# A change to a kernel

A Trainium2 kernel in Tile for eight cores. Each change is traced through the code before it is run; then its result is given, and at the end why.

## The inputs

From the reference program:

~~~python
kernel_name = 'mk_xattn_seq_d1_seqx_r4_086c36'
~~~

The reference program's inputs, by name, type and shape, before any split over the cores:

~~~text
x: bfloat16 [8, 256, 256]
ctx_1024: bfloat16 [8, 77, 256]
L0_xattn_wq: bfloat16 [256, 256]
L0_xattn_bq: bfloat16 [256]
L0_xattn_wk: bfloat16 [256, 256]
L0_xattn_bk: bfloat16 [256]
L0_xattn_wv: bfloat16 [256, 256]
L0_xattn_bv: bfloat16 [256]
L0_xattn_wo: bfloat16 [256, 256]
L0_xattn_bo: bfloat16 [256]
L0_xattn_ln1_g: bfloat16 [256]
L0_xattn_ln1_b: bfloat16 [256]
L0_xattn_ln2_g: bfloat16 [256]
L0_xattn_ln2_b: bfloat16 [256]
L0_xattn_w1: bfloat16 [256, 1024]
L0_xattn_b1: bfloat16 [1024]
L0_xattn_w2: bfloat16 [1024, 256]
L0_xattn_b2: bfloat16 [256]
~~~

## The kernel

This version passes the check below.

~~~python
import concourse.bass as bass
import concourse.tile as tile
from concourse import mybir
from concourse.kernels.custom_comms.operand import get_peer_info
from concourse.libnrt import ArmIdentity
from concourse.masks import make_identity
BF = mybir.dt.bfloat16
F32 = mybir.dt.float32
ALU = mybir.AluOpType
ACTF = mybir.ActivationFunctionType
AX = mybir.AxisListType
ET = mybir.EngineType
POOL = mybir.EngineType.Pool
NODE = 128
SK = 77
KA = 64
KB = SK - KA
RB = 8 * KB
HD = 16
E = 256
EPS = 1e-5
P = 128
WARM = 16
def input_shard_spec():
    batch = ("core_a", "core_b", "hbm")
    return {"x": (batch, None, None), "ctx_1024": (batch, None, None)}
def kernel(tc: tile.TileContext, ins: dict, outs: list) -> None:
    nc = tc.nc
    out = outs[0]
    w = {k.replace("L0_xattn_", ""): v for k, v in ins.items()}
    V, A, G, T, S = nc.vector, nc.scalar, nc.gpsimd, nc.tensor, nc.sync
    with (
        tc.sbuf_pool(name="sb", bufs=1) as sb,
        tc.psum_pool(name="ps", bufs=1) as ps,
    ):
        recv = [sb.tile([P, 8, E], BF, name=f"recv{h}") for h in range(2)]
        x = [sb.tile([P, E], BF, name=f"x{h}") for h in range(2)]
        ctx = sb.tile([P, E], BF, name="ctx")
        wq = sb.tile([P, 2, E], BF, name="wq")
        wk = sb.tile([P, 2, E], BF, name="wk")
        wv = sb.tile([P, 2, E], BF, name="wv")
        wo = sb.tile([P, 2, E], BF, name="wo")
        w1 = sb.tile([P, 2, 4 * E], BF, name="w1")
        w1g = sb.tile([P, 2, 4 * E], BF, name="w1g")
        w2 = sb.tile([P, 8, E], BF, name="w2")
        col = {
            k: sb.tile([P, 2], BF, name=f"c_{k}") for k in ("ln1_g", "ln1_b", "bq", "bk", "bv", "ln2_g", "ln2_b")
        }
        b1r = sb.tile([P, 4 * E], BF, name="b1r")
        bor = sb.tile([P, 2, E], BF, name="bor")
        ones = sb.tile([P, P], BF, name="ones")
        ident = sb.tile([P, P], BF, name="ident")
        eps = sb.tile([P, 1], F32, name="eps")
        dmy = sb.tile([P, E], BF, name="dmy")
        mask8 = sb.tile([P, 8], BF, name="mask8")
        maskB = sb.tile([P, 8], F32, name="maskB")
        maskK = sb.tile([P, 8, KA], BF, name="maskK")
        selA = sb.tile([P, 8, KA], BF, name="selA")
        selB = sb.tile([P, 8, KB], BF, name="selB")
        vA = sb.tile([P, 16, HD + 1], BF, name="vA")
        vB = sb.tile([P, 16, HD + 1], BF, name="vB")
        def wview(a):
            return a[:, :].rearrange("(k p) n -> p k n", p=P)
        def cview(a):
            return a[:].rearrange("(m p) -> p m", p=P)
        def loadc(eng, k):
            eng.dma_start(out=col[k][:], in_=cview(w[k]))
        collective = tc.collective(
            replica_groups=[list(range(8))], shared_outs=[recv[0][:], recv[1][:]], sems=2
        )
        region = tc.manual_schedule(engines={ET.PE, ET.DVE, ET.Activation, ET.Pool, ET.SP})
        region.__enter__()
        S.dma_start(out=ctx[:SK], in_=w["ctx_1024"][0])
        S.dma_start(out=x[0][:], in_=w["x"][0, 0:P, :])
        S.dma_start(out=wk[:], in_=wview(w["wk"]))
        S.dma_start(out=wq[:], in_=wview(w["wq"]))
        S.dma_start(out=x[1][:], in_=w["x"][0, P : 2 * P, :])
        A.preload_act_table_set("natural_log_exp_and_others")
        loadc(A, "bk")
        loadc(A, "bq")
        loadc(G, "ln1_g")
        loadc(G, "ln1_b")
        V.memset(dmy[:], 0.0)
        V.memset(eps[:], EPS)
        mneg = [[sb.tile([P, P], BF, name=f"mneg{h}{m}") for m in range(2)] for h in range(2)]
        for h in range(2):
            for m in range(2):
                V.memset(mneg[h][m][:], 0.0)
        V.memset(ones[:], 1.0)
        V.memset(mask8[:], 1.0)
        V.memset(maskB[:], 1.0)
        V.memset(vA[:], 0.0)
        V.memset(vA[0:KA, 0:16:2, HD:], 1.0)
        V.memset(vA[KA:P, 1:16:2, HD:], 1.0)
        V.memset(b1r[:], 0.0)
        V.memset(bor[:], 0.0)
        def band(t, n):
            G.affine_select(
                out=t[:], in_=t[:], compare_op=ALU.is_ge, fill=0.0, base=0, pattern=[[-n, 8]], channel_multiplier=1
            )
            G.affine_select(
                out=t[:], in_=t[:], compare_op=ALU.is_ge, fill=0.0, base=n - 1, pattern=[[n, 8]], channel_multiplier=-1
            )
        band(mask8, HD)
        make_identity(nc, ident[:])
        band(maskB, KB)
        V.tensor_copy(maskK[:], mask8[:].unsqueeze(2).to_broadcast([P, 8, KA]))
        G.tensor_copy(selA[:], ident[:, :8].unsqueeze(2).to_broadcast([P, 8, KA]))
        G.tensor_copy(selB[:], ident[:, :8].unsqueeze(2).to_broadcast([P, 8, KB]))
        V.memset(recv[0][:, 1:8, :], 0.0)
        V.memset(recv[1][:, 1:8, :], 0.0)
        S.dma_start(out=wv[:], in_=wview(w["wv"]))
        S.dma_start(out=w1[:], in_=wview(w["w1"]))
        loadc(S, "ln2_g")
        S.dma_start(out=wo[:], in_=wview(w["wo"]))
        S.dma_start(out=bor[0:1, 0, :], in_=w["bo"][:].unsqueeze(0))
        loadc(S, "bv")
        loadc(S, "ln2_b")
        S.dma_start(out=b1r[0:1, :], in_=w["b1"][:].unsqueeze(0))
        S.dma_start(out=w2[:], in_=wview(w["w2"]))
        S.dma_start(out=bor[0:1, 1, :], in_=w["b2"][:].unsqueeze(0))
        cc = collective.__enter__()
        dps = ps.tile([P, E], F32, name="dps", tag="a1", bufs=1)
        for _ in range(WARM):
            T.matmul(dps[:], dmy[:, :P], dmy[:], start=True, stop=True)
        st = sb.tile([P, 3, nc.vector.BN_STATS_DIM], F32, name="st")
        mv = sb.tile([P, 3, 2], F32, name="mv")
        lv = sb.tile([P, 3], F32, name="lv")
        rstd = sb.tile([P, 3], F32, name="rstd")
        rows = [ctx[:SK], x[0][:], x[1][:]]
        hat = [sb.tile([P, E], BF, name=f"hat{i}") for i in range(3)]
        npart = [SK, P, P]
        tT = [sb.tile([P, 2, npart[i]], BF, name=f"tT{i}") for i in range(3)]
        def stats(i):
            n = npart[i]
            V.bn_stats(st[:n, i, :], rows[i])
            V.bn_aggr(mv[:n, i, :], st[:n, i, :])
            A.activation(lv[:n, i : i + 1], mv[:n, i, 1:2], ACTF.Ln, bias=eps[:n])
            A.activation(rstd[:n, i : i + 1], lv[:n, i : i + 1], ACTF.Exp, scale=-0.5)
        def norm(i):
            n = npart[i]
            V.tensor_scalar(
                hat[i][:n], rows[i], mv[:n, i, 0:1], rstd[:n, i : i + 1], ALU.subtract, ALU.mult
            )
        gf = sb.tile([P, 2], F32, name="gf")
        def flip(i, tag, bufs):
            n = npart[i]
            tp = ps.tile([P, 2, P], BF, name=f"tp{i}", tag=tag, bufs=bufs)
            for k in range(2):
                T.transpose(tp[:, k, :n], hat[i][:n, k * P : (k + 1) * P], ident[:n, :n])
            V.tensor_scalar(
                tT[i][:, 0, :], tp[:, 0, :n], col["ln1_g"][:, 0:1], col["ln1_b"][:, 0:1], ALU.mult, ALU.add
            )
            A.activation(
                tT[i][:, 1, :], tp[:, 1, :n], ACTF.Identity, scale=gf[:, 1:2], bias=col["ln1_b"][:, 1:2]
            )
        qT = [sb.tile([P, 2, P], BF, name=f"qT{h}") for h in range(2)]
        def project_q(h, tag, bufs):
            qps = ps.tile([P, 2, P], F32, name=f"qps{h}", tag=tag, bufs=bufs)
            for m in range(2):
                for k in range(2):
                    T.matmul(
                        qps[:, m, :], wq[:, k, m * P : (m + 1) * P], tT[1 + h][:, k, :], start=k == 0, stop=k == 1
                    )
            V.tensor_scalar(qT[h][:, 0, :], qps[:, 0, :], col["bq"][:, 0:1], None, ALU.add)
            A.activation(qT[h][:, 1, :], qps[:, 1, :], ACTF.Identity, bias=col["bq"][:, 1:2])
        stats(0)
        stats(1)
        norm(0)
        norm(1)
        V.tensor_copy(gf[:], col["ln1_g"][:])
        flip(0, "s", 2)
        flip(1, "t", 3)
        kps = ps.tile([P, 2, SK], F32, name="kps", tag="s", bufs=2)
        kT = sb.tile([P, 2, SK], BF, name="kT")
        kA = [sb.tile([P, 8, KA], BF, name=f"kA{m}") for m in range(2)]
        kB = [sb.tile([P, 8, KB], BF, name=f"kB{m}") for m in range(2)]
        for m in range(2):
            for k in range(2):
                T.matmul(kps[:, m, :], wk[:, k, m * P : (m + 1) * P], tT[0][:, k, :], start=k == 0, stop=k == 1)
            A.activation(kT[:, m, :], kps[:, m, :], ACTF.Identity, bias=col["bk"][:, m : m + 1])
        def spread(m, half):
            hh = slice(4 * half, 4 * half + 4)
            V.tensor_tensor(
                kA[m][:, hh, :],
                kT[:, m, :KA].unsqueeze(1).to_broadcast([P, 4, KA]),
                maskK[:, hh, :],
                ALU.mult,
            )
        def spread_b(m):
            V.tensor_tensor(
                kB[m][:],
                kT[:, m, KA:].unsqueeze(1).to_broadcast([P, 8, KB]),
                maskK[:, :, :KB],
                ALU.mult,
            )
        spread(0, 0)
        spread_b(0)
        project_q(0, "t", 3)
        spread(0, 1)
        mT = [[sb.tile([P, P], BF, name=f"mT{h}{m}") for m in range(2)] for h in range(2)]
        pA = [sb.tile([P, 2, 4, P], BF, name=f"pA{h}") for h in range(2)]
        pB = [sb.tile([P, 2, P], BF, name=f"pB{h}") for h in range(2)]
        sTm = {}
        sTb = {}
        cA = sb.tile([P, 2, 2, KA], BF, name="cA")
        cB = sb.tile([P, 2, 8, KB], BF, name="cB")
        G.tensor_copy(cA[:], tT[0][:, :, :KA].unsqueeze(2).to_broadcast([P, 2, 2, KA]))
        G.tensor_copy(cB[:], tT[0][:, :, KA:].unsqueeze(2).to_broadcast([P, 2, 8, KB]))
        def smax(h, m, half):
            hh = slice(4 * half, 4 * half + 4)
            s = ps.tile([P, 4, SK], F32, name="s", tag="s", bufs=2)
            T.matmul(s[:, :, :KA], qT[h][:, m, :], kA[m][:, hh, :], start=True, stop=False, skip_group_check=True)
            T.matmul(s[:, :, KA:], qT[h][:, m, :], kB[m][:, hh, :], start=False, stop=True, skip_group_check=True)
            V.tensor_reduce(mneg[h][m][:, hh], s[:], AX.X, ALU.max, negate=True)
            if half == 1:
                tag, bufs = ("m", 1)
                mtp = ps.tile([P, P], BF, name="mtp", tag=tag, bufs=bufs)
                T.transpose(mtp[:], mneg[h][m][:], ident[:])
                A.activation(mT[h][m][:], mtp[:], ACTF.Identity)
        def scores(h, m):
            sT = ps.tile([P, 4, P], F32, name="sT", tag="t", bufs=3)
            sTm[h, m] = sT
            for t in range(4):
                T.matmul(
                    sT[:, t, :], kA[m][:, 2 * t : 2 * t + 2, :], qT[h][:, m, :],
                    start=t == 0, stop=False, skip_group_check=True,
                )
        def scores_b(h, m):
            if m == 0:
                sTb[h] = ps.tile([P, 2, P], F32, name="sTb", tag="t", bufs=3)
            T.matmul(
                sTb[h][:RB, m, :], kB[m][:], qT[h][:, m, :],
                start=m == 0, stop=False, skip_group_check=True,
            )
        def shift(h, m, half):
            for t in (2 * half, 2 * half + 1):
                T.matmul(
                    sTm[h, m][:, t, :],
                    selA[:, 2 * t : 2 * t + 2, :], mT[h][m][:], start=False, stop=t == 3, skip_group_check=True,
                )
        def shift_b(h, m):
            T.matmul(
                sTb[h][:RB, m, :], selB[:], mT[h][m][:], start=False, stop=m == 1, skip_group_check=True,
            )
        def expo(h, m):
            A.activation(pA[h][:, m, :, :], sTm[h, m][:], ACTF.Exp, scale=0.25)
        def expo_b(h):
            A.activation(pB[h][:RB], sTb[h][:RB], ACTF.Exp, scale=0.25)
        smax(0, 0, 0)
        smax(0, 0, 1)
        spread(1, 0)
        spread_b(1)
        spread(1, 1)
        stats(2)
        norm(2)
        scores(0, 0)
        smax(0, 1, 0)
        smax(0, 1, 1)
        shift(0, 0, 0)
        shift(0, 0, 1)
        expo(0, 0)
        flip(2, "m", 1)
        scores(0, 1)
        project_q(1, "m", 1)
        scores_b(0, 0)
        scores_b(0, 1)
        shift(0, 1, 0)
        shift(0, 1, 1)
        expo(0, 1)
        shift_b(0, 0)
        shift_b(0, 1)
        expo_b(0)
        vps = ps.tile([P, 2, E], F32, name="vps", tag="m", bufs=1)
        for k in range(2):
            T.matmul(
                vps[:, 0, :], cA[:, k, :, :], wv[:, k, :],
                start=k == 0, stop=k == 1, skip_group_check=True,
            )
        for k in range(2):
            T.matmul(
                vps[:RB, 1, :], cB[:, k, :, :], wv[:, k, :],
                start=False, stop=k == 1, skip_group_check=True,
            )
        vpa = vps[:, 0, :].rearrange("p (a b) -> p a b", a=16)
        A.activation(vA[0:KA, 0:16:2, :HD], vpa[0:KA, 0:16:2, :], ACTF.Identity)
        A.activation(vA[KA:P, 1:16:2, :HD], vpa[KA:P, 1:16:2, :], ACTF.Identity)
        smax(1, 0, 0)
        smax(1, 0, 1)
        scores(1, 0)
        for m in range(2):
            V.tensor_copy(vB[:RB, 8 * m : 8 * m + 8, HD], maskB[:RB])
            V.tensor_tensor(
                vB[:RB, 8 * m : 8 * m + 8, :HD],
                vps[:RB, 1, m * P : (m + 1) * P].rearrange("p (a b) -> p a b", a=8),
                maskB[:RB].unsqueeze(2).to_broadcast([RB, 8, HD]),
                ALU.mult,
            )
        smax(1, 1, 0)
        smax(1, 1, 1)
        shift(1, 0, 0)
        shift(1, 0, 1)
        expo(1, 0)
        aps = [ps.tile([P, E], F32, name=f"aps{h}", tag=f"a{h}", bufs=1) for h in range(2)]
        def residual(h):
            T.matmul(aps[h][:], ident[:], x[h][:], start=True, stop=False, skip_group_check=True)
            T.matmul(aps[h][:], ones[:], bor[:, 0, :], start=False, stop=False, skip_group_check=True)
            for k in range(2):
                T.matmul(
                    aps[h][:], col["bv"][:, k : k + 1].to_broadcast([P, P]), wo[:, k, :],
                    start=False, stop=False, skip_group_check=True,
                )
        on = [sb.tile([P, 16, HD], BF, name=f"on{h}") for h in range(2)]
        oT = [sb.tile([P, 2, P], BF, name=f"oT{h}") for h in range(2)]
        rs = [sb.tile([P, 16], F32, name=f"rs{h}") for h in range(2)]
        tags = [("m", 1), ("s", 2)]
        ops = {}
        def attend(h):
            tag, bufs = tags[h]
            o = ps.tile([P, 16, HD + 1], F32, name=f"ops{h}", tag=tag, bufs=bufs)
            ops[h] = o
            for m in range(2):
                for t in range(4):
                    T.matmul(
                        o[:, 8 * m + 2 * t : 8 * m + 2 * t + 2, :], pA[h][:, m, t, :],
                        vA[:, 8 * m + 2 * t : 8 * m + 2 * t + 2, :],
                        start=m == 0 and t == 0, stop=False, skip_group_check=True,
                    )
            for m in range(2):
                T.matmul(
                    o[:, 8 * m : 8 * m + 8, :], pB[h][:RB, m, :], vB[:RB, 8 * m : 8 * m + 8, :],
                    start=False, stop=m == 1, skip_group_check=True,
                )
        def attend_norm(h):
            o = ops[h]
            V.reciprocal(rs[h][:], o[:, :, HD])
            V.tensor_tensor(
                on[h][:], o[:, :, :HD], rs[h][:].unsqueeze(2).to_broadcast([P, 16, HD]), ALU.mult
            )
        def project_o(h):
            tag, bufs = tags[h]
            otp = ps.tile([P, 2, P], BF, name=f"otp{h}", tag=tag, bufs=bufs)
            onf = on[h][:].rearrange("p a b -> p (a b)")
            for k in range(2):
                T.transpose(otp[:, k, :], onf[:, k * P : (k + 1) * P], ident[:])
            V.tensor_copy(oT[h][:], otp[:])
            for k in range(2):
                T.matmul(aps[h][:], oT[h][:, k, :], wo[:, k, :], start=False, stop=k == 1, skip_group_check=True)
        st2 = sb.tile([P, 2, nc.vector.BN_STATS_DIM], F32, name="st2")
        mv2 = sb.tile([P, 2, 2], F32, name="mv2")
        rs2 = sb.tile([P, 2], F32, name="rs2")
        ve2 = sb.tile([P, 2], F32, name="ve2")
        nhalf = sb.tile([P, 1], F32, name="nhalf")
        V.memset(nhalf[:], -0.5)
        yh = [sb.tile([P, E], BF, name=f"yh{h}") for h in range(2)]
        yT = [sb.tile([P, 2, P], BF, name=f"yT{h}") for h in range(2)]
        hT = [sb.tile([P, 8, P], BF, name=f"hT{h}") for h in range(2)]
        def ln2(h):
            V.bn_stats(st2[:, h, :], aps[h][:])
            V.bn_aggr(mv2[:, h, :], st2[:, h, :])
            V.tensor_scalar(ve2[:, h : h + 1], mv2[:, h, 1:2], EPS, None, ALU.add)
            G.tensor_tensor(rs2[:, h : h + 1], ve2[:, h : h + 1], nhalf[:], ALU.pow)
        def ln2_norm(h):
            V.tensor_scalar(yh[h][:], aps[h][:], mv2[:, h, 0:1], rs2[:, h : h + 1], ALU.subtract, ALU.mult)
        def flip_y(h):
            tag, bufs = tags[h]
            ytp = ps.tile([P, 2, P], BF, name=f"ytp{h}", tag=tag, bufs=bufs)
            for k in range(2):
                T.transpose(ytp[:, k, :], yh[h][:, k * P : (k + 1) * P], ident[:])
            V.tensor_copy(yT[h][:], ytp[:])
            T.matmul(aps[h][:], ones[:], bor[:, 1, :], start=False, stop=False, skip_group_check=True)
        hps = {}
        def ffn1_bias(h, g):
            hp = ps.tile([P, 4, P], F32, name="hp", tag="t", bufs=3)
            hps[h, g] = hp
            for mm in range(4):
                m = 4 * g + mm
                T.matmul(
                    hp[:, mm, :], b1r[:, m * P : (m + 1) * P], ones[:],
                    start=mm == 0, stop=False, skip_group_check=True,
                )
                for k in range(2):
                    T.matmul(
                        hp[:, mm, :], w1[:, k, m * P : (m + 1) * P], col["ln2_b"][:, k : k + 1].to_broadcast([P, P]),
                        start=False, stop=False, skip_group_check=True,
                    )
        def ffn1(h, g):
            hp = hps[h, g]
            for mm in range(4):
                m = 4 * g + mm
                for k in range(2):
                    T.matmul(
                        hp[:, mm, :], w1g[:, k, m * P : (m + 1) * P], yT[h][:, k, :],
                        start=False, stop=k == 1, skip_group_check=True,
                    )
                if mm % 2 == 1:
                    A.activation(hT[h][:, m - 1 : m + 1, :], hp[:, mm - 1 : mm + 1, :], ACTF.Gelu)
        def ffn2(h):
            for m in range(8):
                T.matmul(aps[h][:], hT[h][:, m, :], w2[:, m, :], start=False, stop=m == 7, skip_group_check=True)
            A.activation(recv[h][:, 0, :P], aps[h][:, :P], ACTF.Identity)
            V.tensor_copy(recv[h][:, 0, P:], aps[h][:, P:])
        for k in range(2):
            G.tensor_scalar(w1g[:, k, :], w1[:, k, :], col["ln2_g"][:, k : k + 1], None, ALU.mult)
        residual(0)
        attend(0)
        scores(1, 1)
        scores_b(1, 0)
        scores_b(1, 1)
        shift(1, 1, 0)
        shift(1, 1, 1)
        expo(1, 1)
        attend_norm(0)
        shift_b(1, 0)
        shift_b(1, 1)
        expo_b(1)
        A.preload_act_table(ACTF.Gelu)
        residual(1)
        project_o(0)
        attend(1)
        ln2(0)
        attend_norm(1)
        ln2_norm(0)
        project_o(1)
        ffn1_bias(0, 0)
        flip_y(0)
        ln2(1)
        ffn1_bias(0, 1)
        ffn1(0, 0)
        ln2_norm(1)
        flip_y(1)
        ffn1_bias(1, 0)
        ffn1(0, 1)
        ffn1_bias(1, 1)
        ffn1(1, 0)
        ffn1(1, 1)
        ffn2(0)
        ffn2(1)
        region.__exit__(None, None, None)
        for arm in tc.SwitchCoreId([POOL], n=NODE):
            r = arm.logical % 8
            if r == 0:
                cc.wait_entry_barrier(synchronizes=[recv[0][:], recv[1][:]])
                total = 0
                for src in range(1, 8):
                    peer = _arm_of(arm.logical + src)
                    total += bin(get_peer_info(peer.pa, arm.pa).peer_dma_mask).count("1")
                for h in range(2):
                    cc.wait_inc(cc.sems[h], total, acquire=[recv[h][:]])
            else:
                to = _arm_of(arm.logical - r)
                info = get_peer_info(arm.pa, to.pa)
                for h in range(2):
                    cc.remote_dma(
                        recv[h][:, r, :],
                        recv[h][:, 0, :],
                        remote_sem=cc.sems[h],
                        pid=info.peer_pid,
                        routing_id=info.peer_routing_id,
                        dma_engine_mask=info.peer_dma_mask,
                    )
        collective.__exit__(None, None, None)
        for h in range(2):
            q = slice(h * P, (h + 1) * P)
            nc.sync.dma_start(out=out[:, q, :].rearrange("b p e -> p b e"), in_=recv[h][:])
def _arm_of(logical):
    for k in range(NODE):
        a = ArmIdentity(k, n=NODE)
        if a.logical == logical:
            return a
    raise AssertionError(logical)
~~~

## The check

Each version is built for the chip and then run in the instruction-level simulator with its race detector on. The run must end, and the outputs must be finite and agree with the reference within bounds. A version can fail by a data race, a semaphore race, a deadlock, NaN or inf, wrong values, a read of memory that it has not written, or a refusal by the build. The simulator fills memory that was never written with NaN and refuses most reads of bytes that still belong to an earlier tile. Tile gives a tile its slot at its first write; tiles of one tag take their slots in the order in which the code first writes them, while other ready work may be reordered; a deadlock over slots is found when the kernel is built.

## Change 1, to the kernel above

~~~diff
--- before.py
+++ after.py
@@ -65,16 +65,15 @@
             return a[:].rearrange("(m p) -> p m", p=P)
         def loadc(eng, k):
             eng.dma_start(out=col[k][:], in_=cview(w[k]))
-        collective = tc.collective(
-            replica_groups=[list(range(8))], shared_outs=[recv[0][:], recv[1][:]], sems=2
-        )
+        mneg = sb.tile([P, 4, P], BF, name="mneg")
         region = tc.manual_schedule(engines={ET.PE, ET.DVE, ET.Activation, ET.Pool, ET.SP})
         region.__enter__()
+        bank = lambda b, shape, dt, name: ps.tile(shape, dt, name=name, tag=f"b{b}", bufs=1)
         S.dma_start(out=ctx[:SK], in_=w["ctx_1024"][0])
         S.dma_start(out=x[0][:], in_=w["x"][0, 0:P, :])
+        S.dma_start(out=x[1][:], in_=w["x"][0, P : 2 * P, :])
         S.dma_start(out=wk[:], in_=wview(w["wk"]))
         S.dma_start(out=wq[:], in_=wview(w["wq"]))
-        S.dma_start(out=x[1][:], in_=w["x"][0, P : 2 * P, :])
         A.preload_act_table_set("natural_log_exp_and_others")
         loadc(A, "bk")
         loadc(A, "bq")
@@ -82,18 +81,15 @@
         loadc(G, "ln1_b")
         V.memset(dmy[:], 0.0)
         V.memset(eps[:], EPS)
-        mneg = [[sb.tile([P, P], BF, name=f"mneg{h}{m}") for m in range(2)] for h in range(2)]
-        for h in range(2):
-            for m in range(2):
-                V.memset(mneg[h][m][:], 0.0)
-        V.memset(ones[:], 1.0)
         V.memset(mask8[:], 1.0)
         V.memset(maskB[:], 1.0)
-        V.memset(vA[:], 0.0)
-        V.memset(vA[0:KA, 0:16:2, HD:], 1.0)
-        V.memset(vA[KA:P, 1:16:2, HD:], 1.0)
-        V.memset(b1r[:], 0.0)
-        V.memset(bor[:], 0.0)
+        V.memset(mneg[:], 0.0)
+        V.memset(ones[:], 1.0)
+        V.tensor_copy(b1r[:].rearrange("p (a b) -> p a b", a=4), dmy[:].unsqueeze(1).to_broadcast([P, 4, E]))
+        V.tensor_copy(bor[:], dmy[:].unsqueeze(1).to_broadcast([P, 2, E]))
+        V.tensor_copy(recv[0][:, 1:8, :], dmy[:].unsqueeze(1).to_broadcast([P, 7, E]))
+        A.activation(recv[1][:, 1:6, :], dmy[:].unsqueeze(1).to_broadcast([P, 5, E]), ACTF.Identity)
+        V.tensor_copy(recv[1][:, 6:8, :], dmy[:].unsqueeze(1).to_broadcast([P, 2, E]))
         def band(t, n):
             G.affine_select(
                 out=t[:], in_=t[:], compare_op=ALU.is_ge, fill=0.0, base=0, pattern=[[-n, 8]], channel_multiplier=1
@@ -103,12 +99,9 @@
             )
         band(mask8, HD)
         make_identity(nc, ident[:])
-        band(maskB, KB)
-        V.tensor_copy(maskK[:], mask8[:].unsqueeze(2).to_broadcast([P, 8, KA]))
+        G.tensor_copy(maskK[:], mask8[:].unsqueeze(2).to_broadcast([P, 8, KA]))
         G.tensor_copy(selA[:], ident[:, :8].unsqueeze(2).to_broadcast([P, 8, KA]))
         G.tensor_copy(selB[:], ident[:, :8].unsqueeze(2).to_broadcast([P, 8, KB]))
-        V.memset(recv[0][:, 1:8, :], 0.0)
-        V.memset(recv[1][:, 1:8, :], 0.0)
         S.dma_start(out=wv[:], in_=wview(w["wv"]))
         S.dma_start(out=w1[:], in_=wview(w["w1"]))
         loadc(S, "ln2_g")
@@ -119,10 +112,11 @@
         S.dma_start(out=b1r[0:1, :], in_=w["b1"][:].unsqueeze(0))
         S.dma_start(out=w2[:], in_=wview(w["w2"]))
         S.dma_start(out=bor[0:1, 1, :], in_=w["b2"][:].unsqueeze(0))
-        cc = collective.__enter__()
-        dps = ps.tile([P, E], F32, name="dps", tag="a1", bufs=1)
-        for _ in range(WARM):
-            T.matmul(dps[:], dmy[:, :P], dmy[:], start=True, stop=True)
+        dps = bank(7, [P, E], F32, "dps")
+        def spin(n, c):
+            for _ in range(n):
+                T.matmul(dps[:, :c], dmy[:, :P], dmy[:, :c], start=True, stop=True)
+        spin(15, E)
         st = sb.tile([P, 3, nc.vector.BN_STATS_DIM], F32, name="st")
         mv = sb.tile([P, 3, 2], F32, name="mv")
         lv = sb.tile([P, 3], F32, name="lv")
@@ -130,179 +124,229 @@
         rows = [ctx[:SK], x[0][:], x[1][:]]
         hat = [sb.tile([P, E], BF, name=f"hat{i}") for i in range(3)]
         npart = [SK, P, P]
-        tT = [sb.tile([P, 2, npart[i]], BF, name=f"tT{i}") for i in range(3)]
+        tT = [[sb.tile([P, npart[i]], BF, name=f"tT{i}{k}") for k in range(2)] for i in range(3)]
+        gf = sb.tile([P, 2], F32, name="gf")
         def stats(i):
+            V.bn_stats(st[: npart[i], i, :], rows[i])
+        def aggr(i):
             n = npart[i]
-            V.bn_stats(st[:n, i, :], rows[i])
             V.bn_aggr(mv[:n, i, :], st[:n, i, :])
+        def rsq(i):
+            n = npart[i]
             A.activation(lv[:n, i : i + 1], mv[:n, i, 1:2], ACTF.Ln, bias=eps[:n])
             A.activation(rstd[:n, i : i + 1], lv[:n, i : i + 1], ACTF.Exp, scale=-0.5)
-        def norm(i):
+        def norm(eng, i):
             n = npart[i]
-            V.tensor_scalar(
+            eng.tensor_scalar(
                 hat[i][:n], rows[i], mv[:n, i, 0:1], rstd[:n, i : i + 1], ALU.subtract, ALU.mult
             )
-        gf = sb.tile([P, 2], F32, name="gf")
-        def flip(i, tag, bufs):
+        def flip(i, tp):
             n = npart[i]
-            tp = ps.tile([P, 2, P], BF, name=f"tp{i}", tag=tag, bufs=bufs)
-            for k in range(2):
-                T.transpose(tp[:, k, :n], hat[i][:n, k * P : (k + 1) * P], ident[:n, :n])
-            V.tensor_scalar(
-                tT[i][:, 0, :], tp[:, 0, :n], col["ln1_g"][:, 0:1], col["ln1_b"][:, 0:1], ALU.mult, ALU.add
-            )
-            A.activation(
-                tT[i][:, 1, :], tp[:, 1, :n], ACTF.Identity, scale=gf[:, 1:2], bias=col["ln1_b"][:, 1:2]
-            )
-        qT = [sb.tile([P, 2, P], BF, name=f"qT{h}") for h in range(2)]
-        def project_q(h, tag, bufs):
-            qps = ps.tile([P, 2, P], F32, name=f"qps{h}", tag=tag, bufs=bufs)
-            for m in range(2):
-                for k in range(2):
-                    T.matmul(
-                        qps[:, m, :], wq[:, k, m * P : (m + 1) * P], tT[1 + h][:, k, :], start=k == 0, stop=k == 1
-                    )
-            V.tensor_scalar(qT[h][:, 0, :], qps[:, 0, :], col["bq"][:, 0:1], None, ALU.add)
-            A.activation(qT[h][:, 1, :], qps[:, 1, :], ACTF.Identity, bias=col["bq"][:, 1:2])
+            for k in range(2):
+                T.transpose(tp[k], hat[i][:n, k * P : (k + 1) * P], ident[:n, :n])
+        def gain(eng, i, k, tp):
+            if eng is V:
+                V.tensor_scalar(
+                    tT[i][k][:], tp[k], col["ln1_g"][:, k : k + 1], col["ln1_b"][:, k : k + 1], ALU.mult, ALU.add
+                )
+            else:
+                A.activation(
+                    tT[i][k][:], tp[k], ACTF.Identity, scale=gf[:, k : k + 1], bias=col["ln1_b"][:, k : k + 1]
+                )
+        qT = [[sb.tile([P, P], BF, name=f"qT{h}{m}") for m in range(2)] for h in range(2)]
+        def project_q(h, m, qps):
+            for k in range(2):
+                T.matmul(qps, wq[:, k, m * P : (m + 1) * P], tT[1 + h][k][:], start=k == 0, stop=k == 1)
+        def evac_q(eng, h, m, qps):
+            b = col["bq"][:, m : m + 1]
+            if eng is V:
+                V.tensor_scalar(qT[h][m][:], qps, b, None, ALU.add)
+            else:
+                A.activation(qT[h][m][:], qps, ACTF.Identity, bias=b)
         stats(0)
+        aggr(0)
+        rsq(0)
         stats(1)
-        norm(0)
-        norm(1)
+        aggr(1)
+        rsq(1)
+        norm(V, 0)
         V.tensor_copy(gf[:], col["ln1_g"][:])
-        flip(0, "s", 2)
-        flip(1, "t", 3)
-        kps = ps.tile([P, 2, SK], F32, name="kps", tag="s", bufs=2)
-        kT = sb.tile([P, 2, SK], BF, name="kT")
+        tp0 = [bank(k, [P, SK], BF, f"tp0{k}")[:] for k in range(2)]
+        flip(0, tp0)
+        spin(2, P)
+        stats(2)
+        norm(V, 1)
+        gain(V, 0, 0, tp0)
+        gain(A, 0, 1, tp0)
+        aggr(2)
+        G.tensor_scalar(rstd[:, 2:3], mv[:, 2, 1:2], EPS, -0.5, ALU.add, ALU.pow)
+        norm(G, 2)
+        tp1 = [bank(2 + k, [P, P], BF, f"tp1{k}")[:] for k in range(2)]
+        flip(1, tp1)
+        spin(2, P)
+        kps = [bank(4 + m, [P, SK], F32, f"kps{m}") for m in range(2)]
+        kT = [sb.tile([P, SK], BF, name=f"kT{m}") for m in range(2)]
         kA = [sb.tile([P, 8, KA], BF, name=f"kA{m}") for m in range(2)]
         kB = [sb.tile([P, 8, KB], BF, name=f"kB{m}") for m in range(2)]
         for m in range(2):
             for k in range(2):
-                T.matmul(kps[:, m, :], wk[:, k, m * P : (m + 1) * P], tT[0][:, k, :], start=k == 0, stop=k == 1)
-            A.activation(kT[:, m, :], kps[:, m, :], ACTF.Identity, bias=col["bk"][:, m : m + 1])
-        def spread(m, half):
+                T.matmul(kps[m][:], wk[:, k, m * P : (m + 1) * P], tT[0][k][:], start=k == 0, stop=k == 1)
+        gain(V, 1, 0, tp1)
+        gain(A, 1, 1, tp1)
+        V.tensor_scalar(kT[0][:], kps[0][:], col["bk"][:, 0:1], None, ALU.add)
+        A.activation(kT[1][:], kps[1][:], ACTF.Identity, bias=col["bk"][:, 1:2])
+        qps0 = [bank(6, [P, P], F32, "qps00")[:], bank(0, [P, P], F32, "qps01")[:]]
+        for m in range(2):
+            project_q(0, m, qps0[m])
+        def spread(eng, m, half):
             hh = slice(4 * half, 4 * half + 4)
-            V.tensor_tensor(
+            eng.tensor_tensor(
                 kA[m][:, hh, :],
-                kT[:, m, :KA].unsqueeze(1).to_broadcast([P, 4, KA]),
+                kT[m][:, :KA].unsqueeze(1).to_broadcast([P, 4, KA]),
                 maskK[:, hh, :],
                 ALU.mult,
             )
-        def spread_b(m):
-            V.tensor_tensor(
+        def spread_b(eng, m):
+            eng.tensor_tensor(
                 kB[m][:],
-                kT[:, m, KA:].unsqueeze(1).to_broadcast([P, 8, KB]),
+                kT[m][:, KA:].unsqueeze(1).to_broadcast([P, 8, KB]),
                 maskK[:, :, :KB],
                 ALU.mult,
             )
-        spread(0, 0)
-        spread_b(0)
-        project_q(0, "t", 3)
-        spread(0, 1)
+        spread(V, 0, 0)
+        spread_b(V, 0)
+        evac_q(A, 0, 0, qps0[0])
+        evac_q(A, 0, 1, qps0[1])
+        spread(V, 0, 1)
+        spread(V, 1, 0)
+        spread_b(G, 1)
+        spread(G, 1, 1)
         mT = [[sb.tile([P, P], BF, name=f"mT{h}{m}") for m in range(2)] for h in range(2)]
-        pA = [sb.tile([P, 2, 4, P], BF, name=f"pA{h}") for h in range(2)]
+        pA = [[sb.tile([P, 4, P], BF, name=f"pA{h}{m}") for m in range(2)] for h in range(2)]
         pB = [sb.tile([P, 2, P], BF, name=f"pB{h}") for h in range(2)]
-        sTm = {}
-        sTb = {}
+        def raw(h, m, half, b):
+            hh = slice(4 * half, 4 * half + 4)
+            s = bank(b, [P, 4, SK], F32, f"s{h}{m}{half}")
+            T.matmul(s[:, :, :KA], qT[h][m][:], kA[m][:, hh, :], start=True, stop=False, skip_group_check=True)
+            T.matmul(s[:, :, KA:], qT[h][m][:], kB[m][:, hh, :], start=False, stop=True, skip_group_check=True)
+            return s
+        def rowmax(h, m, half, s):
+            V.tensor_reduce(
+                mneg[:, 2 * h + m, 4 * half : 4 * half + 4], s[:], AX.X, ALU.max, negate=True
+            )
+        def flip_max(h, m, b):
+            mtp = bank(b, [P, P], BF, f"mtp{h}{m}")
+            T.transpose(mtp[:], mneg[:, 2 * h + m, :], ident[:])
+            A.activation(mT[h][m][:], mtp[:], ACTF.Identity)
+        def scores(h, m, b):
+            sT = bank(b, [P, 4, P], F32, f"sT{h}{m}")
+            for t in range(4):
+                T.matmul(
+                    sT[:, t, :], kA[m][:, 2 * t : 2 * t + 2, :], qT[h][m][:],
+                    start=t == 0, stop=False, skip_group_check=True,
+                )
+            return sT
+        def scores_b(h, b):
+            sT = bank(b, [P, 2, P], F32, f"sTb{h}")
+            for m in range(2):
+                T.matmul(
+                    sT[:RB, m, :], kB[m][:], qT[h][m][:], start=m == 0, stop=False, skip_group_check=True
+                )
+            return sT
+        def shift(h, m, sT):
+            for t in range(4):
+                T.matmul(
+                    sT[:, t, :], selA[:, 2 * t : 2 * t + 2, :], mT[h][m][:],
+                    start=False, stop=t == 3, skip_group_check=True,
+                )
+            A.activation(pA[h][m][:], sT[:], ACTF.Exp, scale=0.25)
+        def shift_b(h, sT):
+            for m in range(2):
+                T.matmul(
+                    sT[:RB, m, :], selB[:], mT[h][m][:], start=False, stop=m == 1, skip_group_check=True
+                )
+            A.activation(pB[h][:RB], sT[:RB], ACTF.Exp, scale=0.25)
+        s0 = raw(0, 0, 0, 1)
+        s1 = raw(0, 0, 1, 2)
+        sT00 = scores(0, 0, 3)
+        rowmax(0, 0, 0, s0)
+        rowmax(0, 0, 1, s1)
+        s2 = raw(0, 1, 0, 5)
+        s3 = raw(0, 1, 1, 6)
+        tp2b = bank(4, [P, 2, P], BF, "tp2")
+        tp2 = [tp2b[:, k, :] for k in range(2)]
+        flip(2, tp2)
+        gain(A, 2, 0, tp2)
+        gain(A, 2, 1, tp2)
+        flip_max(0, 0, 0)
+        rowmax(0, 1, 0, s2)
+        rowmax(0, 1, 1, s3)
         cA = sb.tile([P, 2, 2, KA], BF, name="cA")
         cB = sb.tile([P, 2, 8, KB], BF, name="cB")
-        G.tensor_copy(cA[:], tT[0][:, :, :KA].unsqueeze(2).to_broadcast([P, 2, 2, KA]))
-        G.tensor_copy(cB[:], tT[0][:, :, KA:].unsqueeze(2).to_broadcast([P, 2, 8, KB]))
-        def smax(h, m, half):
-            hh = slice(4 * half, 4 * half + 4)
-            s = ps.tile([P, 4, SK], F32, name="s", tag="s", bufs=2)
-            T.matmul(s[:, :, :KA], qT[h][:, m, :], kA[m][:, hh, :], start=True, stop=False, skip_group_check=True)
-            T.matmul(s[:, :, KA:], qT[h][:, m, :], kB[m][:, hh, :], start=False, stop=True, skip_group_check=True)
-            V.tensor_reduce(mneg[h][m][:, hh], s[:], AX.X, ALU.max, negate=True)
-            if half == 1:
-                tag, bufs = ("m", 1)
-                mtp = ps.tile([P, P], BF, name="mtp", tag=tag, bufs=bufs)
-                T.transpose(mtp[:], mneg[h][m][:], ident[:])
-                A.activation(mT[h][m][:], mtp[:], ACTF.Identity)
-        def scores(h, m):
-            sT = ps.tile([P, 4, P], F32, name="sT", tag="t", bufs=3)
-            sTm[h, m] = sT
-            for t in range(4):
-                T.matmul(
-                    sT[:, t, :], kA[m][:, 2 * t : 2 * t + 2, :], qT[h][:, m, :],
-                    start=t == 0, stop=False, skip_group_check=True,
-                )
-        def scores_b(h, m):
-            if m == 0:
-                sTb[h] = ps.tile([P, 2, P], F32, name="sTb", tag="t", bufs=3)
-            T.matmul(
-                sTb[h][:RB, m, :], kB[m][:], qT[h][:, m, :],
-                start=m == 0, stop=False, skip_group_check=True,
-            )
-        def shift(h, m, half):
-            for t in (2 * half, 2 * half + 1):
-                T.matmul(
-                    sTm[h, m][:, t, :],
-                    selA[:, 2 * t : 2 * t + 2, :], mT[h][m][:], start=False, stop=t == 3, skip_group_check=True,
-                )
-        def shift_b(h, m):
-            T.matmul(
-                sTb[h][:RB, m, :], selB[:], mT[h][m][:], start=False, stop=m == 1, skip_group_check=True,
-            )
-        def expo(h, m):
-            A.activation(pA[h][:, m, :, :], sTm[h, m][:], ACTF.Exp, scale=0.25)
-        def expo_b(h):
-            A.activation(pB[h][:RB], sTb[h][:RB], ACTF.Exp, scale=0.25)
-        smax(0, 0, 0)
-        smax(0, 0, 1)
-        spread(1, 0)
-        spread_b(1)
-        spread(1, 1)
-        stats(2)
-        norm(2)
-        scores(0, 0)
-        smax(0, 1, 0)
-        smax(0, 1, 1)
-        shift(0, 0, 0)
-        shift(0, 0, 1)
-        expo(0, 0)
-        flip(2, "m", 1)
-        scores(0, 1)
-        project_q(1, "m", 1)
-        scores_b(0, 0)
-        scores_b(0, 1)
-        shift(0, 1, 0)
-        shift(0, 1, 1)
-        expo(0, 1)
-        shift_b(0, 0)
-        shift_b(0, 1)
-        expo_b(0)
-        vps = ps.tile([P, 2, E], F32, name="vps", tag="m", bufs=1)
+        for k in range(2):
+            G.tensor_copy(cA[:, k], tT[0][k][:, :KA].unsqueeze(1).to_broadcast([P, 2, KA]))
+            G.tensor_copy(cB[:, k], tT[0][k][:, KA:].unsqueeze(1).to_broadcast([P, 8, KB]))
+        G.memset(vA[:], 0.0)
+        G.memset(vA[0:KA, 0:16:2, HD:], 1.0)
+        G.memset(vA[KA:P, 1:16:2, HD:], 1.0)
+        qps1 = bank(4, [P, 2, P], F32, "qps1")
+        for m in range(2):
+            project_q(1, m, qps1[:, m, :])
+        shift(0, 0, sT00)
+        for m in range(2):
+            evac_q(A, 1, m, qps1[:, m, :])
+        sT01 = scores(0, 1, 1)
+        sTb0 = scores_b(0, 2)
+        flip_max(0, 1, 0)
+        s4 = raw(1, 0, 0, 5)
+        s5 = raw(1, 0, 1, 6)
+        rowmax(1, 0, 0, s4)
+        rowmax(1, 0, 1, s5)
+        shift(0, 1, sT01)
+        shift_b(0, sTb0)
+        sT10 = scores(1, 0, 3)
+        collective = tc.collective(
+            replica_groups=[list(range(8))], shared_outs=[recv[0][:], recv[1][:]], sems=2
+        )
+        cc = collective.__enter__()
+        vps = bank(4, [P, 2, E], F32, "vps")
         for k in range(2):
             T.matmul(
-                vps[:, 0, :], cA[:, k, :, :], wv[:, k, :],
-                start=k == 0, stop=k == 1, skip_group_check=True,
+                vps[:, 0, :], cA[:, k, :, :], wv[:, k, :], start=k == 0, stop=k == 1, skip_group_check=True
             )
         for k in range(2):
             T.matmul(
-                vps[:RB, 1, :], cB[:, k, :, :], wv[:, k, :],
-                start=False, stop=k == 1, skip_group_check=True,
+                vps[:RB, 1, :], cB[:, k, :, :], wv[:, k, :], start=False, stop=k == 1, skip_group_check=True
             )
         vpa = vps[:, 0, :].rearrange("p (a b) -> p a b", a=16)
+        vBr = sb.tile([P, 16, HD], BF, name="vBr")
         A.activation(vA[0:KA, 0:16:2, :HD], vpa[0:KA, 0:16:2, :], ACTF.Identity)
         A.activation(vA[KA:P, 1:16:2, :HD], vpa[KA:P, 1:16:2, :], ACTF.Identity)
-        smax(1, 0, 0)
-        smax(1, 0, 1)
-        scores(1, 0)
+        A.activation(vBr[:RB], vps[:RB, 1, :].rearrange("p (a b) -> p a b", a=16), ACTF.Identity)
+        band(maskB, KB)
         for m in range(2):
-            V.tensor_copy(vB[:RB, 8 * m : 8 * m + 8, HD], maskB[:RB])
-            V.tensor_tensor(
+            G.tensor_tensor(
                 vB[:RB, 8 * m : 8 * m + 8, :HD],
-                vps[:RB, 1, m * P : (m + 1) * P].rearrange("p (a b) -> p a b", a=8),
+                vBr[:RB, 8 * m : 8 * m + 8, :],
                 maskB[:RB].unsqueeze(2).to_broadcast([RB, 8, HD]),
                 ALU.mult,
             )
-        smax(1, 1, 0)
-        smax(1, 1, 1)
-        shift(1, 0, 0)
-        shift(1, 0, 1)
-        expo(1, 0)
-        aps = [ps.tile([P, E], F32, name=f"aps{h}", tag=f"a{h}", bufs=1) for h in range(2)]
-        def residual(h):
+            G.tensor_copy(vB[:RB, 8 * m : 8 * m + 8, HD], maskB[:RB])
+        for g in range(2):
+            for k in range(2):
+                c = slice(512 * g, 512 * g + 512)
+                G.tensor_scalar(w1g[:, k, c], w1[:, k, c], col["ln2_g"][:, k : k + 1], None, ALU.mult)
+        s6 = raw(1, 1, 0, 5)
+        s7 = raw(1, 1, 1, 6)
+        flip_max(1, 0, 0)
+        rowmax(1, 1, 0, s6)
+        rowmax(1, 1, 1, s7)
+        shift(1, 0, sT10)
+        sT11 = scores(1, 1, 1)
+        sTb1 = scores_b(1, 2)
+        aps = [None, None]
+        def residual(h, b):
+            aps[h] = bank(b, [P, E], F32, f"aps{h}")
             T.matmul(aps[h][:], ident[:], x[h][:], start=True, stop=False, skip_group_check=True)
             T.matmul(aps[h][:], ones[:], bor[:, 0, :], start=False, stop=False, skip_group_check=True)
             for k in range(2):
@@ -313,16 +357,14 @@
         on = [sb.tile([P, 16, HD], BF, name=f"on{h}") for h in range(2)]
         oT = [sb.tile([P, 2, P], BF, name=f"oT{h}") for h in range(2)]
         rs = [sb.tile([P, 16], F32, name=f"rs{h}") for h in range(2)]
-        tags = [("m", 1), ("s", 2)]
         ops = {}
-        def attend(h):
-            tag, bufs = tags[h]
-            o = ps.tile([P, 16, HD + 1], F32, name=f"ops{h}", tag=tag, bufs=bufs)
+        def attend(h, b):
+            o = bank(b, [P, 16, HD + 1], F32, f"ops{h}")
             ops[h] = o
             for m in range(2):
                 for t in range(4):
                     T.matmul(
-                        o[:, 8 * m + 2 * t : 8 * m + 2 * t + 2, :], pA[h][:, m, t, :],
+                        o[:, 8 * m + 2 * t : 8 * m + 2 * t + 2, :], pA[h][m][:, t, :],
                         vA[:, 8 * m + 2 * t : 8 * m + 2 * t + 2, :],
                         start=m == 0 and t == 0, stop=False, skip_group_check=True,
                     )
@@ -337,44 +379,42 @@
             V.tensor_tensor(
                 on[h][:], o[:, :, :HD], rs[h][:].unsqueeze(2).to_broadcast([P, 16, HD]), ALU.mult
             )
+        def flip_o(eng, h, b):
+            otp = bank(b, [P, 2, P], BF, f"otp{h}")
+            onf = on[h][:].rearrange("p a b -> p (a b)")
+            for k in range(2):
+                T.transpose(otp[:, k, :], onf[:, k * P : (k + 1) * P], ident[:])
+            if eng is V:
+                V.tensor_copy(oT[h][:], otp[:])
+            else:
+                A.activation(oT[h][:], otp[:], ACTF.Identity)
         def project_o(h):
-            tag, bufs = tags[h]
-            otp = ps.tile([P, 2, P], BF, name=f"otp{h}", tag=tag, bufs=bufs)
-            onf = on[h][:].rearrange("p a b -> p (a b)")
-            for k in range(2):
-                T.transpose(otp[:, k, :], onf[:, k * P : (k + 1) * P], ident[:])
-            V.tensor_copy(oT[h][:], otp[:])
             for k in range(2):
                 T.matmul(aps[h][:], oT[h][:, k, :], wo[:, k, :], start=False, stop=k == 1, skip_group_check=True)
         st2 = sb.tile([P, 2, nc.vector.BN_STATS_DIM], F32, name="st2")
         mv2 = sb.tile([P, 2, 2], F32, name="mv2")
         rs2 = sb.tile([P, 2], F32, name="rs2")
-        ve2 = sb.tile([P, 2], F32, name="ve2")
-        nhalf = sb.tile([P, 1], F32, name="nhalf")
-        V.memset(nhalf[:], -0.5)
         yh = [sb.tile([P, E], BF, name=f"yh{h}") for h in range(2)]
         yT = [sb.tile([P, 2, P], BF, name=f"yT{h}") for h in range(2)]
         hT = [sb.tile([P, 8, P], BF, name=f"hT{h}") for h in range(2)]
         def ln2(h):
             V.bn_stats(st2[:, h, :], aps[h][:])
             V.bn_aggr(mv2[:, h, :], st2[:, h, :])
-            V.tensor_scalar(ve2[:, h : h + 1], mv2[:, h, 1:2], EPS, None, ALU.add)
-            G.tensor_tensor(rs2[:, h : h + 1], ve2[:, h : h + 1], nhalf[:], ALU.pow)
+            G.tensor_scalar(rs2[:, h : h + 1], mv2[:, h, 1:2], EPS, -0.5, ALU.add, ALU.pow)
         def ln2_norm(h):
             V.tensor_scalar(yh[h][:], aps[h][:], mv2[:, h, 0:1], rs2[:, h : h + 1], ALU.subtract, ALU.mult)
-        def flip_y(h):
-            tag, bufs = tags[h]
-            ytp = ps.tile([P, 2, P], BF, name=f"ytp{h}", tag=tag, bufs=bufs)
+        def flip_y(h, b):
+            ytp = bank(b, [P, 2, P], BF, f"ytp{h}")
             for k in range(2):
                 T.transpose(ytp[:, k, :], yh[h][:, k * P : (k + 1) * P], ident[:])
             V.tensor_copy(yT[h][:], ytp[:])
             T.matmul(aps[h][:], ones[:], bor[:, 1, :], start=False, stop=False, skip_group_check=True)
         hps = {}
-        def ffn1_bias(h, g):
-            hp = ps.tile([P, 4, P], F32, name="hp", tag="t", bufs=3)
+        def ffn1_bias(h, g, b):
+            hp = bank(b, [P, 2, P], F32, f"hp{h}{g}")
             hps[h, g] = hp
-            for mm in range(4):
-                m = 4 * g + mm
+            for mm in range(2):
+                m = 2 * g + mm
                 T.matmul(
                     hp[:, mm, :], b1r[:, m * P : (m + 1) * P], ones[:],
                     start=mm == 0, stop=False, skip_group_check=True,
@@ -386,56 +426,52 @@
                     )
         def ffn1(h, g):
             hp = hps[h, g]
-            for mm in range(4):
-                m = 4 * g + mm
+            for mm in range(2):
+                m = 2 * g + mm
                 for k in range(2):
                     T.matmul(
                         hp[:, mm, :], w1g[:, k, m * P : (m + 1) * P], yT[h][:, k, :],
                         start=False, stop=k == 1, skip_group_check=True,
                     )
-                if mm % 2 == 1:
-                    A.activation(hT[h][:, m - 1 : m + 1, :], hp[:, mm - 1 : mm + 1, :], ACTF.Gelu)
-        def ffn2(h):
-            for m in range(8):
+            A.activation(hT[h][:, 2 * g : 2 * g + 2, :], hp[:], ACTF.Gelu)
+        def ffn2(h, g):
+            for m in (2 * g, 2 * g + 1):
                 T.matmul(aps[h][:], hT[h][:, m, :], w2[:, m, :], start=False, stop=m == 7, skip_group_check=True)
-            A.activation(recv[h][:, 0, :P], aps[h][:, :P], ACTF.Identity)
-            V.tensor_copy(recv[h][:, 0, P:], aps[h][:, P:])
-        for k in range(2):
-            G.tensor_scalar(w1g[:, k, :], w1[:, k, :], col["ln2_g"][:, k : k + 1], None, ALU.mult)
-        residual(0)
-        attend(0)
-        scores(1, 1)
-        scores_b(1, 0)
-        scores_b(1, 1)
-        shift(1, 1, 0)
-        shift(1, 1, 1)
-        expo(1, 1)
+        residual(0, 7)
+        attend(0, 4)
         attend_norm(0)
-        shift_b(1, 0)
-        shift_b(1, 1)
-        expo_b(1)
+        flip_max(1, 1, 0)
+        shift(1, 1, sT11)
+        shift_b(1, sTb1)
+        flip_o(V, 0, 4)
         A.preload_act_table(ACTF.Gelu)
-        residual(1)
+        residual(1, 6)
         project_o(0)
-        attend(1)
+        attend(1, 5)
         ln2(0)
         attend_norm(1)
+        ffn1_bias(0, 0, 0)
+        ffn1_bias(0, 1, 3)
         ln2_norm(0)
+        flip_o(V, 1, 5)
+        flip_y(0, 4)
         project_o(1)
-        ffn1_bias(0, 0)
-        flip_y(0)
         ln2(1)
-        ffn1_bias(0, 1)
-        ffn1(0, 0)
+        ffn1_bias(0, 2, 1)
+        ffn1_bias(0, 3, 2)
+        for g in range(4):
+            ffn1(0, g)
         ln2_norm(1)
-        flip_y(1)
-        ffn1_bias(1, 0)
-        ffn1(0, 1)
-        ffn1_bias(1, 1)
-        ffn1(1, 0)
-        ffn1(1, 1)
-        ffn2(0)
-        ffn2(1)
+        flip_y(1, 5)
+        for g in range(4):
+            ffn1_bias(1, g, (0, 3, 1, 2)[g])
+            ffn2(0, g)
+        for g in range(4):
+            ffn1(1, g)
+        V.tensor_copy(recv[0][:, 0, :], aps[0][:])
+        for g in range(4):
+            ffn2(1, g)
+        V.tensor_copy(recv[1][:, 0, :], aps[1][:])
         region.__exit__(None, None, None)
         for arm in tc.SwitchCoreId([POOL], n=NODE):
             r = arm.logical % 8
~~~

### Trace

1. Hunks in order.
 - Setup: `collective` is built later. `mneg` becomes one `[P,4,P]` tile. `bank` gives tags b0..b7 with `bufs=1`. The x[1] load moves earlier.
 - Zeroing: b1r, bor and recv become copies of `dmy`. recv[1] is split between ScalarE (1:6) and VectorE (6:8). The vA memsets move to Pool, and maskK and the maskB band move on or to Pool.
 - Warm-up: `spin` writes dps in b7.
 - Layer norm: tT, qT and kT are split into tiles; row 2's rstd and norm move to Pool.
 - Scores: raw/rowmax/flip_max/scores/shift are rewritten over named banks.
 - Values: `cc` is entered just before vps; vBr is new; the vB products move to Pool; w1g is made in four pieces.
 - Tail: hp halves to `[P,2,P]`, ln2 uses Pool add/pow, ffn2 is split by g, and recv[:,0] is written by VectorE alone.

2. PSUM space. Eight tags with one slot each make 8 × 2 KiB = 16 KiB, the whole of PSUM. The largest tiles: `vps` 2·256·4 = 2048 B, `sT` 4·128·4 = 2048 B, s 4·77·4 = 1232 B, ops 16·17·4 = 1088 B. Each fits one bank. The old tags were a0, a1, m, two s and three t, also eight.

3. Does any bank's next tile get written before the earlier tile's last access in code order? That could deadlock with `bufs=1`.
 - b0: tp00 (gain V), qps01 (evac A), mtp00, mtp01, mtp10, mtp11 (each evacuated inside `flip_max`), hp00 (Gelu in `ffn1(0,0)`), hp10.
 - b1: tp01, s000 (`rowmax(0,0,0,s0)`), sT01 (`shift(0,1,sT01)`), then `sT11 = scores(1,1,1)`, `shift(1,1,sT11)`, hp02, hp12.
 - b2: tp10, s001, sTb0 (`shift_b(0,sTb0)` precedes `scores_b(1,2)`), sTb1, hp03, hp13.
 - b3: tp11, sT00 (`shift(0,0,sT00)`), sT10 (`shift(1,0,sT10)`), hp01, hp11.
 - b4: kps0, tp2, qps1, vps (three ScalarE reads), ops0 (`attend_norm(0)`), otp0, ytp0.
 - b5: kps1, s2, s4, s6, ops1 (`attend_norm(1)` precedes `flip_o(V,1,5)`), otp1, ytp1.
 - b6: qps00, s3, s5, s7 (`rowmax(1,1,1,s7)` precedes `residual(1,6)`), aps1.
 - b7: dps (last `spin(2,P)`), aps0.
 Every last access precedes the next first write, so slot waits point backward and form no cycle. The tuple `(0,3,1,2)[g]` repeats the banks hp(0,g) used.

4. Do data dependencies also point backward? Each `flip_max(h,m)` follows both of its rowmaxes: (0,0) after s0/s1, (0,1) after s2/s3, (1,0) after s4/s5, (1,1) after s6/s7. Each shift follows its flip_max, and `shift_b(0)` and `shift_b(1)` follow the m=1 flips. `attend(0,4)` follows the exps for pA[0] and pB[0]. `attend(1,5)` follows `shift(1,1)` and `shift_b(1)`. No read precedes its producer.

5. Do accumulation flags survive the regrouping? The Trainium skill's PSUM page says `first_mm` clears bits over the bank and written quadrants, and later matmuls overwrite where clear. In hp, mm=0 starts; mm=1's bias matmul finds clear bits in columns 128..255 and overwrites, then weight matmuls add. Nothing else starts in that bank before `ffn1` adds. In sT, t=0 starts and t=1..3 overwrite; the shifts then add. In sTb and vps the 104-row part spans all four quadrants, cleared by the first start. In qps1, the m=1 start clears bits but not m=0's finished data, and nothing adds to m=0 later. Spins start only in b7, before aps0.

6. Does aps get read at the right sum? For h=0: residual, `project_o(0)`, `ln2(0)`, `ln2_norm(0)`, then `flip_y(0,4)` adds b2 and ffn2 adds m=0..7 over g=0..3. The copy `V.tensor_copy(recv[0][:,0,:], aps[0][:])` follows g=3. For h=1 the order is the same. Same-bank ordering between TensorE and VectorE within one tile comes from Tile's tracking.

7. Is anything read unwritten? recv[0] 1:8 is covered; recv[1] has 1:6 plus 6:8; slot 0 comes from the final copies. b1r is 4·256 = 1024 columns and bor 2·256, both zeroed before their row-0 DMAs. vA is fully zeroed on Pool before ScalarE fills `:HD`, with ones at HD for rows 0..63 even heads and 64..127 odd heads. vB[:104] gets `:HD` and HD for both m; only :104 is read. mneg is zeroed whole and rowmax writes columns 0..7 of `2*h+m`. maskB is set to 1 by VectorE and banded before Pool reads it. gf's two columns are copied before the first ScalarE gain. `cA[:,k]` and `cB[:,k]` cover both k.

8. Are Pool's new operands legal? kT, maskK, vBr, maskB, mv, mv2, x[1] and w1 are all SBUF; vps reaches Pool only through vBr, written by ScalarE. So the rule that GpSimd cannot touch PSUM holds. `G.tensor_scalar(..., EPS, -0.5, ALU.add, ALU.pow)` gives (var+eps)^-0.5; Pool already ran pow in tensor_tensor. The skill does not say whether the two-operation immediate form accepts pow on Pool; this remains a small doubt. Pool-to-Pool rstd then norm stays on equal partitions, and Tile supplies the dependency too.

9. Are the shapes right on transposes? tp0 outputs are `[128,77]` 2-byte. The odd count zeroes the half-word at column 77, per the PSUM page's warning. That lies past the tile in a bank padded for that tile alone, with k=0 and k=1 in different banks, and nobody reads it. The other transposes have 128 columns.

10. Do the activation tables hold? The last Exp is in `shift_b(1)`, before `A.preload_act_table(ACTF.Gelu)`; after it come only Gelu calls, because flip_o takes the V branch. rstd for row 2 and ln2 avoid ScalarE.

11. Can a peer write recv before the local zeroing ends? All three zeroing writes precede `cc = collective.__enter__()` in code, with `shared_outs` naming both recv tiles, and the receiver still runs `wait_entry_barrier(synchronizes=...)`. The ScalarE part is an ordinary tracked access. Sends read slot 0 after `V.tensor_copy`. Sem counts and the remote loop are unchanged. A further novelty is constructing `tc.collective` inside the manual region; its builder code is not printed, while `__enter__` was already inside it.

12. Numerics: vBr adds a bf16 rounding that vB would have applied anyway, since the mask is 0 or 1. Splitting w1g does not alter values.

13. Weighing: no certain fault was found. The riskiest new access is ScalarE's zeroing of recv[1] against remote writes, closed by `shared_outs=[recv[0][:], recv[1][:]]` entered after it. The remaining doubts are the Pool add/pow form and the late collective construction. The forecast is a pass.

Verdict before the run: it passes the check (chance of passing: 83 in 100).

### Result

The version was refused by the build.

~~~text
AssertionError: tensor_scalar on nc.gpsimd: op0=add and op1=pow must each be one of bypass, add, subtract, mult, max, min, is_equal, is_gt, is_ge, is_le, is_lt, the Pool engine's TENSOR_SCALAR op set (neuron-cc: NCC_IXCG966 "Instruction engine check failed (Pool)"; a bit-vector op pair is a Vector-engine-only form there, NCC_IBIR766). not_equal and the bit-vector ops run on nc.vector.tensor_scalar; divide, pow, mod and abs_max on neither engine's tensor_scalar
~~~

## Trying a fix

The message refuses op0=add with op1=pow in `tensor_scalar` on `nc.gpsimd`; pow is outside the listed Pool set and belongs to neither engine's `tensor_scalar`, so moving the call to VectorE would not help. Change 1 writes that pair twice: for `rstd[:, 2:3]`, and in `ln2`, called for both h. The message names one call; its pair fits both. Step 8 left this form as a doubt and did not decide it. The passing kernel used `G.tensor_tensor(..., nhalf[:], ALU.pow)`, which the change removed with `ve2` and `nhalf`. A repair can supply the sum through a permitted add and the power through `tensor_tensor`. Both stay on Pool, as the change intended. `nhalf` must be filled before row 2's use, so its memset goes beside that of `eps`.

~~~diff
--- before.py
+++ after.py
@@ -52,4 +52,6 @@
         ident = sb.tile([P, P], BF, name="ident")
         eps = sb.tile([P, 1], F32, name="eps")
+        nhalf = sb.tile([P, 1], F32, name="nhalf")
+        ve = sb.tile([P, 1], F32, name="ve")
         dmy = sb.tile([P, E], BF, name="dmy")
         mask8 = sb.tile([P, 8], BF, name="mask8")
@@ -82,4 +84,5 @@
         V.memset(dmy[:], 0.0)
         V.memset(eps[:], EPS)
+        V.memset(nhalf[:], -0.5)
         V.memset(mask8[:], 1.0)
         V.memset(maskB[:], 1.0)
@@ -180,5 +183,6 @@
         gain(A, 0, 1, tp0)
         aggr(2)
-        G.tensor_scalar(rstd[:, 2:3], mv[:, 2, 1:2], EPS, -0.5, ALU.add, ALU.pow)
+        G.tensor_scalar(ve[:], mv[:, 2, 1:2], EPS, None, ALU.add)
+        G.tensor_tensor(rstd[:, 2:3], ve[:], nhalf[:], ALU.pow)
         norm(G, 2)
         tp1 = [bank(2 + k, [P, P], BF, f"tp1{k}")[:] for k in range(2)]
@@ -395,4 +399,5 @@
         mv2 = sb.tile([P, 2, 2], F32, name="mv2")
         rs2 = sb.tile([P, 2], F32, name="rs2")
+        ve2 = sb.tile([P, 2], F32, name="ve2")
         yh = [sb.tile([P, E], BF, name=f"yh{h}") for h in range(2)]
         yT = [sb.tile([P, 2, P], BF, name=f"yT{h}") for h in range(2)]
@@ -401,5 +406,6 @@
             V.bn_stats(st2[:, h, :], aps[h][:])
             V.bn_aggr(mv2[:, h, :], st2[:, h, :])
-            G.tensor_scalar(rs2[:, h : h + 1], mv2[:, h, 1:2], EPS, -0.5, ALU.add, ALU.pow)
+            G.tensor_scalar(ve2[:, h : h + 1], mv2[:, h, 1:2], EPS, None, ALU.add)
+            G.tensor_tensor(rs2[:, h : h + 1], ve2[:, h : h + 1], nhalf[:], ALU.pow)
         def ln2_norm(h):
             V.tensor_scalar(yh[h][:], aps[h][:], mv2[:, h, 0:1], rs2[:, h : h + 1], ALU.subtract, ALU.mult)
~~~

Both refused pairs become a single add, which the message lists, and the `tensor_tensor` pow that the passing kernel already ran. The values are the same (var+eps)^-0.5. The three small tiles hold 16 bytes of data per partition, and `nhalf` is written before both uses. What remains is a second fault that the refusal hid, most likely in the late construction of `collective` or in the rearranged banks. Their order held when traced, so a pass is likelier. Chance of passing: 77 in 100.

The patched version passed the check.

The run confirms that single-operation adds and the `tensor_tensor` powers build and pass together, and that the late `collective` and the rearranged banks, which the forecast still doubted, pass this check; the patched version was not run on a chip. The patch cures the fault for the check. It gives up the fused form: each use now takes two Pool instructions and an intermediate tile. Neither site was tested alone.

## Why change 1 failed

The message supplies the rule: on Pool, what `tensor_scalar` may compute is a list of its own, and both operations of the call have to be in it. Another instruction's operations do not extend that list. Before the change row 2 took its power through ScalarE's `Ln` and `Exp`, and `ln2` took it through `G.tensor_tensor` against `nhalf`, so no `tensor_scalar` carried `pow`.

On a chip. The build refuses this version, so no program exists and nothing reaches a chip.

The trace in hindsight. Step 8 met the deciding line and let it go. It noted that "Pool already ran pow in tensor_tensor" and left the immediate form as "a small doubt"; step 13 repeated that and still forecast a pass. What was assumed is that an operation accepted in one instruction is accepted in another on the same engine. The printed code gave a sign against it: the passing `ln2` spent a VectorE add, a tile `ve2` and a constant tile `nhalf` to feed `G.tensor_tensor(..., ALU.pow)`, and the diff replaced them with one instruction. That is a sign, not proof; the operation list itself first appears in the message.

Step 12 holds: before the change the mask multiplied the PSUM values and rounded once, and `vBr` rounds at the copy; the 0-or-1 mask keeps the result equal. The bank order in step 3 recounts correctly, and the patched version, which leaves it alone, passed.

To carry over. When a change moves an operation into another instruction or onto another engine, check each operation against the set allowed for that instruction on that engine; that Pool accepts `pow` in `tensor_tensor` does not show that its `tensor_scalar` does.
